# A change to a kernel

A Trainium2 kernel in raw Bass. Each change is traced through the code before it is run; then its result is given, and at the end why.

## The inputs

From the reference program:

~~~python
kernel_name = 'mk_audio_tower_d2_tok_audfeat512_r4_de65a2'
~~~

The reference program's inputs, by name, type and shape:

~~~text
x: float32 [32, 256, 7]
L0_tok_W: float32 [128, 4680]
L0_tok_b: float32 [128]
L0_attn_Wq: float32 [128, 128]
L0_attn_bq: float32 [128]
L0_attn_Wk: float32 [128, 128]
L0_attn_bk: float32 [128]
L0_ffn_Wr: float32 [128, 8]
L0_ffn_br: float32 [8]
L0_ffn_W1: float32 [8, 128, 512]
L0_ffn_b1: float32 [8, 512]
L0_ffn_W2: float32 [8, 512, 128]
L0_ffn_b2: float32 [8, 128]
L1_attn_Wq: float32 [128, 128]
L1_attn_bq: float32 [128]
L1_attn_Wk: float32 [128, 128]
L1_attn_bk: float32 [128]
L1_attn_Wv: float32 [128, 128]
L1_attn_bv: float32 [128]
L1_attn_Wo: float32 [128, 128]
L1_attn_bo: float32 [128]
L1_attn_rel_k: float32 [137, 16]
L1_attn_rel_v: float32 [137, 16]
L1_ffn_gate_w: float32 [64, 128]
L1_ffn_w1: float32 [64, 128, 64]
L1_ffn_w3: float32 [64, 128, 64]
L1_ffn_w2: float32 [64, 64, 128]
L1_ffn_sw1: float32 [128, 128]
L1_ffn_sw3: float32 [128, 128]
L1_ffn_sw2: float32 [128, 128]
~~~

## The kernel

This version passes the check below. Parts that the changes do not touch are left out, as marked.

~~~python
import concourse.bass as bass
from concourse import mybir
from contextlib import ExitStack
import numpy as np
FP32 = mybir.dt.float32
FP32R = mybir.dt.float32r
BF16 = mybir.dt.bfloat16
U32 = mybir.dt.uint32
I32 = mybir.dt.int32
ALU = mybir.AluOpType
ACT = mybir.ActivationFunctionType
AX = mybir.AxisListType
P = 128
B, T, CIN, D = 32, 256, 7, 128
# ... lines 15 to 17 left out
NT = 2 * B
EPS = 1e-5
# ... lines 20 to 79 left out
def signature_tokens(nc, K, h, stats, x_t, step_time, w_main, w_low, tok_b, consts, fuzzy, behind):
# ... lines 81 to 86 left out
    after, upto, ident = K["after"], K["upto"], K["ident"]
    early, late, narrow, c_in = consts
    with Bench(nc, "tok") as m:
# ... lines 90 to 136 left out
        with nc.Block() as block:
# ... lines 138 to 155 left out
            def _(dve):
# ... lines 157 to 216 left out
                def combine(b, s, first=False):
# ... lines 218 to 389 left out
            def _(pe):
# ... lines 391 to 398 left out
                def accumulate(b, s, first=False):
# ... lines 400 to 514 left out
def norm_factors(nc, stats, mean, rstd, stage):
    with Bench(nc, stage) as m:
        spread = m.sb("spread", [P, NT])
        var = m.sb("var", [P, NT])
        vec, var_ready, std_ready = m.sem("vec"), m.sem("var_ready"), m.sem("std_ready")
        mean_e, m2_e, mean_o, m2_o = (stats[:, :, k] for k in (1, 2, 4, 5))
        with nc.Block() as block:
            @block.vector
            def _(dve):
# ... lines 524 to 532 left out
                nc.vector.tensor_scalar(var[:], var[:], EPS, None, ALU.add).then_inc(var_ready, 1)
# ... lines 534 to 536 left out
            def _(act):
                act.wait_ge(var_ready, 1)
                nc.scalar.activation(var[:], var[:], ACT.Sqrt).then_inc(std_ready, 1)
# ... lines 540 to 564 left out
def fuzzy_attention(nc, K, h, mean, rstd, stats, weights, x_slots, no_token, tables, cleared, behind, sent, padded):
# ... lines 566 to 568 left out
    CT = 2 * G
# ... lines 570 to 573 left out
    with Bench(nc, "fuz") as m:
# ... lines 575 to 585 left out
        spread, var, newton, root = (m.sb(n, small) for n in "spread var newton root".split())
        center = m.sb("center", small)
# ... lines 588 to 591 left out
        logits, mask = m.sb("logits", wide), m.sb("mask", wide)
        onehot, first = ring("onehot", wide), ring("first", small)
        both = [m.sb(f"both{j}", wide, BF16) for j in range(2)]
        before, chunk_sum = m.sb("before", [P, E0]), m.sb("chunk_sum", [P, E0])
        before_b = [m.sb(f"before_b{j}", [P, E0], BF16) for j in range(2)]
        best, place = m.sb("best", small), m.sb("place", small)
# ... lines 598 to 620 left out
        with nc.Block(no_gpsimd_drain=True) as block:
# ... lines 622 to 630 left out
            def _(dve):
                def rows(b):
                    if b >= U:
                        dve.wait_ge(out_done, b - U + 1)
                    normalise(nc, x[b % U][:, 0, :], h, mean, rstd, 2 * b)
                    normalise(nc, x[b % U][:, 1, :], h, mean, rstd, 2 * b + 1).then_inc(x_ready, 1)
# ... lines 637 to 643 left out
                def factors(b):
                    r = b % 2
                    dve.wait_ge(e_ready, b + 1)
                    if b >= 2:
                        dve.wait_ge(fall_ready, b - 1)
                        dve.wait_ge(f_ready, b - 1)
                    nc.vector.reciprocal(inv[r][:], total[r][:]).then_inc(inv_ready, 1)
                    dve.wait_ge(inv_ready, b + 1)
                    nc.vector.tensor_scalar(fall_by[r][:], inv[r][:], -1.0, None, ALU.mult).then_inc(by_ready, 1)
# ... lines 653 to 661 left out
                def add(b):
# ... lines 663 to 670 left out
                    last.then_inc(stats_ready, 1)
                link = Chain(dve, vec)
                def normalised(c, k):
                    n = c % NB
                    dve.wait_ge(rstd_ready, c + 1)
# ... lines 676 to 704 left out
                def locate(c):
# ... lines 706 to 720 left out
                def plan(c):
# ... lines 722 to 737 left out
                    link(nc.vector.scalar_tensor_tensor(starts[:], starts[:], -float(P), K["region"][:],
                                                        ALU.mult, ALU.add))
                    link(nc.vector.tensor_reduce(expert_f[:], past[:], AX.X, ALU.add))
                    nc.vector.tensor_scalar(tile_expert[:], expert_f[:], float(E0 - 1), None, ALU.min)
# ... lines 742 to 747 left out
                    nc.vector.scalar_tensor_tensor(tile_at[:], K["tile_no"][:], float(P), at_f[:],
                                                   ALU.mult, ALU.add).then_inc(tables_ready, 1)
                def last_factors():
                    c = N - 1
                    mean_e, m2_e, mean_o, m2_o = (stats[:, c * CT:NT, k] for k in (1, 2, 4, 5))
                    dve.wait_ge(stats_ready, B)
                    dve.wait_ge(rstd_ready, c)
                    dve.wait_ge(y_ready, 2 * c - 2)
                    link(nc.vector.tensor_tensor(spread[:], mean_e, mean_o, ALU.subtract))
                    link(nc.vector.scalar_tensor_tensor(spread[:], spread[:], 0.25, spread[:], ALU.mult, ALU.mult))
                    link(nc.vector.tensor_tensor(var[:], m2_e, m2_o, ALU.add))
                    link(nc.vector.scalar_tensor_tensor(var[:], var[:], 1.0 / D, spread[:], ALU.mult, ALU.add))
                    nc.vector.tensor_scalar(var[:], var[:], EPS, None, ALU.add).then_inc(var_ready, 1)
                    link(nc.vector.tensor_tensor(center[:], mean_e, mean_o, ALU.add))
                    dve.wait_ge(std_ready, 1)
                    link(nc.vector.reciprocal(rstd0[c % 2][:], var[:]))
                    nc.vector.scalar_tensor_tensor(shift0[c % 2][:], center[:], -0.5, rstd0[c % 2][:], ALU.mult, ALU.mult)\
                        .then_inc(rstd_ready, 1)
                def step(b):
                    on(b + 2, maxima)
                    on(b + 1, membership)
                    on(b + 4, rows)
                    on(b + 2, factors)
                    on(b, add)
                    if b == B:
                        last_factors()
                        choose(N - 2)
                        locate(N - 2)
# ... lines 776 to 778 left out
                    chunk(b, 11, lambda c: c == N - 2 or locate(c))
# ... lines 780 to 788 left out
            def _(act):
# ... lines 790 to 800 left out
                def read_turned(b):
                    act.wait_ge(turned, b + 1)
                    if b >= 2:
                        act.wait_ge(qk_done, b - 1)
                    nc.scalar.activation(xT[b % 2][:], turn_ps[:, 0, :], ACT.Copy).then_inc(xT_ready, 1)
# ... lines 806 to 832 left out
                def step(b):
# ... lines 834 to 836 left out
                    on(b + 4, read_turned)
# ... lines 838 to 840 left out
                    if b == B:
                        read_rows(N - 2, 1)
                        act.wait_ge(var_ready, 1)
                        nc.scalar.activation(var[:], var[:], ACT.Sqrt).then_inc(std_ready, 1)
# ... lines 845 to 847 left out
            def _(pool):
                link = Chain(pool, gp)
                def factors0(c):
                    j = c % 2
                    tiles = slice(c * CT, (c + 1) * CT)
                    mean_e, m2_e, mean_o, m2_o = (stats[:, tiles, k] for k in (1, 2, 4, 5))
                    pool.wait_ge(stats_ready, (c + 1) * G)
                    if c >= 2:
                        pool.wait_ge(y_ready, 2 * c - 2)
                    link(nc.gpsimd.tensor_tensor(center[:], mean_e, mean_o, ALU.add))
                    link(nc.gpsimd.tensor_tensor(spread[:], mean_e, mean_o, ALU.subtract))
                    link(nc.gpsimd.tensor_tensor(spread[:], spread[:], spread[:], ALU.mult))
                    link(nc.gpsimd.tensor_scalar(spread[:], spread[:], 0.25, EPS, ALU.mult, ALU.add))
                    link(nc.gpsimd.tensor_tensor(var[:], m2_e, m2_o, ALU.add))
                    link(nc.gpsimd.tensor_scalar(var[:], var[:], 1.0 / D, None, ALU.mult))
                    link(nc.gpsimd.tensor_tensor(var[:], var[:], spread[:], ALU.add))
                    link(nc.gpsimd.tensor_scalar(root[:].bitcast(I32), var[:].bitcast(I32), -0.5, float(0x5f3759df),
                                                 ALU.mult, ALU.add))
                    for k in range(3):
                        link(nc.gpsimd.tensor_tensor(newton[:], root[:], root[:], ALU.mult))
                        link(nc.gpsimd.tensor_tensor(newton[:], newton[:], var[:], ALU.mult))
                        link(nc.gpsimd.tensor_scalar(newton[:], newton[:], -0.5, 1.5, ALU.mult, ALU.add))
                        link(nc.gpsimd.tensor_tensor(root[:] if k < 2 else rstd0[j][:], root[:], newton[:], ALU.mult))
                    link(nc.gpsimd.tensor_tensor(center[:], center[:], rstd0[j][:], ALU.mult))
                    nc.gpsimd.tensor_scalar(shift0[j][:], center[:], -0.5, None, ALU.mult).then_inc(rstd_ready, 1)
# ... lines 873 to 890 left out
            def _(pe):
# ... lines 892 to 905 left out
                def scores(b):
                    r = b % 2
                    pe.wait_ge(qk_ready, b + 1)
                    if b >= 2:
                        pe.wait_ge(e_ready, b - 1)
                    for s in range(2):
                        last = nc.tensor.matmul(score_ps[r][:, s, 0:L], qT[r][:, s * P:(s + 1) * P],
                                                kT[r][:, 0:L], start=True, stop=True)
                    last.then_inc(score_done, 1)
# ... lines 915 to 943 left out
                def route(c):
                    pe.wait_ge(yT_ready, 2 * c + 2)
                    pe.wait_ge(h_ready, min(G * c + 9, B))
                    if c >= 1:
                        pe.wait_ge(both_ready, c)
                    for t in range(CT):
                        last = nc.tensor.matmul(logit_ps[:, t, :], yT[t // G][:, t % G, :], gate_sb[:],
                                                start=True, stop=True)
                    last.then_inc(logit_done, 1)
                def count(c):
# ... lines 954 to 972 left out
                def step(b):
                    on(b + 2, scores)
                    on(b + 3, project)
                    chunk(b, 10, lambda c: c == N - 2 or route(c))
                    chunk(b, 11, lambda c: c == N - 2 or count(c))
# ... lines 978 to 982 left out
                    if b == B:
                        route(N - 2)
                        count(N - 2)
# ... lines 986 to 988 left out
def clear_slots(x_slots, y0_rows, x1_slots, y1_rows, no_token, no_pair, zeros, cleared, cleared1, placed, eng):
    n = PER * AGAIN
    def clear(rows, count, done):
        width = PER * rows.shape[1]
        for r in range(0, count, P * n):
            eng.dma_start(rows[r:r + P * n, :].rearrange("(p k n) d -> p k (n d)", p=P, k=AGAIN),
# ... lines 995 to 1001 left out
def experts_top1(nc, K, x_slots, y0_rows, tile_expert, tile_at, loaded, attention, slots_sent, padded, y_out):
# ... lines 1003 to 1006 left out
    with Bench(nc, "exp0") as m:
# ... lines 1008 to 1027 left out
        with nc.Block(no_gpsimd_drain=True) as block:
# ... lines 1029 to 1068 left out
            def _(dve):
# ... lines 1070 to 1098 left out
                PIECE = 16
                FIRST = 8
                def attention_tables(n):
                    bq, bv, vends, vtab = (attention.sb[k] for k in ("bq", "bv", "value_ends", "value_table"))
                    if n == 0:
                        attention.wait(dve)
                        nc.vector.tensor_scalar(bq[:], bq[:], 1.0 / float(D) ** 0.5, None, ALU.mult)
                    if 0 <= n < 2 * (P // PIECE):
                        t, lo = ((1, 0), (0, 2 * P))[n // (P // PIECE)]
                        rows = slice(lo + n % (P // PIECE) * PIECE, lo + (n % (P // PIECE) + 1) * PIECE)
                        nc.vector.tensor_tensor(vtab[:, rows, :], vtab[:, rows, :],
                                                vends[:, t:t + 1, 0:HD].to_broadcast([P, PIECE, HD]), ALU.subtract)\
# ... lines 1111 to 1120 left out
            def _(act):
                def read_turned(i, j):
                    n = U * i + j
                    act.wait_ge(turned, n + 1)
                    if old(i, j, 2):
                        act.wait_ge(hid_done, n - 1)
                    nc.scalar.activation(xT[j % 2][:], turn_ps[j % 2][:, 0:P], ACT.Copy).then_inc(xT_ready, 1)
# ... lines 1128 to 1136 left out
                def step(i, j):
                    if later(i, j, 2):
                        read_turned(*later(i, j, 2))
# ... lines 1140 to 1186 left out
RB = 2
CT1 = 2 * RB
NC1 = B // RB
# ... lines 1190 to 1206 left out
def attention_weights(bench, w):
    def rows(name):
        return w[name].partition_broadcast(P)
    return Ahead(bench, {
        "wq": ([P, D], w["rel_wq"]), "bq": ([P, 1], w["rel_bq"]),
        "wk": ([P, D], w["rel_wk"]), "bk": ([P, 1], w["rel_bk"]),
        "wv": ([P, D], w["rel_wv"]), "bv": ([P, D], rows("rel_bv")),
        "wo": ([P, D], w["rel_wo"]), "bo": ([P, D], rows("rel_bo")),
        "value_ends": ([P, 2, D], rows("rel_vends")),
# ... lines 1216 to 1218 left out
SG = 8
def relative_attention(nc, K, h, mean, rstd, stats, y0_rows, o_rows, q_rows, weights, x1_slots, xT_rows, placed, y0_out, sent):
    SCALE = 1.0 / float(D) ** 0.5
    ident = K["ident"]
    with Bench(nc, "rel") as m:
# ... lines 1224 to 1260 left out
        center, spread, var, root, newton = (m.sb(n, [P, 2]) for n in "center spread var root newton".split())
        rstd1, shift1 = ([m.sb(f"{n}{j}", [P, 2]) for j in range(2)] for n in ("rstd1_", "shift1_"))
# ... lines 1263 to 1269 left out
        both = [m.sb(f"both{j}", wide, BF16) for j in range(2)]
        before, before_b, chunk_sum = m.sb("before", [P, E1N]), m.sb("before_b", [P, E1N], BF16), m.sb("chunk_sum", [P, E1N])
# ... lines 1272 to 1280 left out
        (stats_ready, gp, rstd_ready, rows_ready, rows_turned, route_read, logit_done, top_ready, odds_ready, vec, both_ready, count_done,
         work_ready, place_ready, before_ready, share_ready, over_ready) = (m.sem(n) for n in (
             "stats_ready gp rstd_ready rows_ready rows_turned route_read logit_done top_ready odds_ready vec both_ready count_done "
# ... lines 1284 to 1289 left out
        xs = [rows_of[g // 2][:, g % 2 * GP:g % 2 * GP + GP] for g in range(SG)]
# ... lines 1291 to 1297 left out
        xs_in = [m.sem(f"xs_in{g}") for g in range(SG)]
        CH = 8
# ... lines 1300 to 1311 left out
        def chunk_at(bb, lag):
            return (bb - lag) // RB if bb >= lag and (bb - lag) % RB == 0 and (bb - lag) // RB < NC1 else None
        def late(q):
            return q + 2 >= NC1
# ... lines 1316 to 1333 left out
        def locate(engine, eng, link, q):
# ... lines 1335 to 1339 left out
            eng.wait_ge(rows_ready, RB * q + RB)
            eng.wait_ge(place_ready, q + 1)
            link(engine.tensor_scalar(valid[:], place[q % 2][:], float(CAP), None, ALU.is_lt))
            link(engine.tensor_tensor(valid[:], valid[:], K["real"][:, tiles].unsqueeze(1).to_broadcast(small), ALU.mult))
            link(engine.tensor_scalar(row[:], first[q % 2][:], -float(CAP), float(CAP * E1N), ALU.mult, ALU.add))
# ... lines 1345 to 1357 left out
        with nc.Block(no_gpsimd_drain=True) as block:
            @block.sync
            def _(sp):
# ... lines 1361 to 1384 left out
                def keep_turned(b):
                    sp.wait_ge(route_read, b + 1)
# ... lines 1387 to 1395 left out
                def load_shared(half):
                    sp.wait_ge(s_done, NU * (B - 1 + half))
                    for j in range(2):
                        sp.wait_ge(xt_out[j], 16 * SG)
                    sp.wait_ge(qp_ready, B)
                    sp.wait_ge(pv_done, 2 * (B - 1))
                    for g in range(4 * half, 4 * half + 4):
                        sp.dma_start(xs[g], xT_rows[:, g * GP:(g + 1) * GP]).then_inc(xs_in[g], 16)
                for j in range(U0):
                    sp.wait_ge(y0_out[j], 16 * (ST0 // U0))
                for c in range(NCH):
                    sp.dma_start(y_at[c], y0_rows[0:ROWS0, :].rearrange("(p n) d -> p n d", p=P)[:, c * CH:(c + 1) * CH, :])\
                        .then_inc(y_in[c], 16)
                repeat_queries(0, 0)
# ... lines 1410 to 1418 stand in the diff
                for j in range(2):
                    sp.wait_ge(xt_out[j], 16 * B // 2)
            @block.tensor
            def _(pe):
# ... lines 1423 to 1467 left out
                def turn_e(b, u):
# ... lines 1469 to 1473 left out
                    if u == 0 and b > LAG_X:
                        pe.wait_ge(route_read, b - LAG_X)
# ... lines 1476 to 1528 left out
                def turn_x1(b):
                    pe.wait_ge(rows_ready, b + 1)
                    if b >= 1:
                        pe.wait_ge(top_ready, b)
                    if b + LAG_X >= LAG_COUNT:
                        pe.wait_ge(work_ready, (b + LAG_X - LAG_COUNT) // RB + 1)
                    for t in range(2):
                        last = nc.tensor.transpose(to_turn[:, t * P:(t + 1) * P],
                                                   x1[b // RB % NX1][:, 2 * (b % RB) + t, 0, 0:D], ident[:])
                    last.then_inc(rows_turned, 1)
                def logits(b):
                    pe.wait_ge(route_read, b + 1)
                    for t in range(2):
                        last = nc.tensor.matmul(logit_ps[:, t, :], turned1[b % 2][:, t * P:(t + 1) * P],
                                                gate_sb[:], start=True, stop=True, skip_group_check=True)
                    last.then_inc(logit_done, 1)
                def count(q):
# ... lines 1546 to 1555 left out
                def shared_up(g):
                    j = g % 2
                    pe.wait_ge(xs_in[g], 16)
                    if g >= 2:
                        pe.wait_ge(s_added, g - 1)
                    nc.tensor.matmul(p1[j], sw1_sb, xs[g], start=True, stop=True, skip_group_check=True)
                    nc.tensor.matmul(p3[j], sw3_sb, xs[g], start=True, stop=True, skip_group_check=True).then_inc(s_up, 1)
                def shared_down(g):
                    j = g % 2
                    pe.wait_ge(s_hid_ready, g + 1)
                    for t in range(G):
                        last = nc.tensor.matmul(p1[j][:, t * P:(t + 1) * P], s_hid[j][:, t * P:(t + 1) * P], sw2_sb,
                                                start=True, stop=True, skip_group_check=True)
                    last.then_inc(s_down, 1)
                def route(bb, u):
                    if u == 1:
                        if chunk_at(bb, LAG_COUNT) is not None:
                            pe.wait_ge(route_read, min(bb - LAG_X, B))
                            count(chunk_at(bb, LAG_COUNT))
                        if LAG_TOP <= bb < B + LAG_TOP:
                            logits(bb - LAG_TOP)
                    if u == 3 and LAG_X <= bb < B + LAG_X:
                        turn_x1(bb - LAG_X)
                def slot(b, u, r):
# ... lines 1580 to 1590 left out
                    else:
                        shared_up(u - 2)
# ... lines 1593 to 1596 left out
                    if u == 1:
# ... lines 1598 to 1600 left out
                        route(b, u)
# ... lines 1602 to 1609 left out
                    if u == 3:
                        pe.wait_ge(eT_v, NU * b + u + 1)
                        route(b, u)
# ... lines 1613 to 1630 left out
                    position_scores(0, 1, 0)
                def tail():
                    pe.wait_ge(rv_read, NU * B)
                    turn_o(B - 1, 1, last=True)
# ... lines 1635 to 1663 stand in the diff
                def read_x(b):
                    act.wait_ge(xT_done, b + 1)
                    nc.scalar.activation(xT[:], pa, ACT.Copy).then_inc(xT_ready, 1)
                def read_k(b, r):
# ... lines 1668 to 1712 left out
                def read_n(b, s):
                    act.wait_ge(oT_done, 2 * b + s + 1)
                    if s == 1 or after(b, 1):
                        act.wait_ge(out_done, 2 * b + s)
                    nc.scalar.activation(oT[:], pb[:, 0:P], ACT.Copy).then_inc(oT_ready, 1)
                def rows(b):
                    n, t0 = b // RB % NX1, 2 * (b % RB)
                    act.wait_ge(rstd_ready, b + 1)
                    if b // RB >= NX1:
                        act.wait_ge(sent[n], SENT1 * (b // RB // NX1))
                    if b == 0:
                        act.wait_ge(rows_added, NCH)
                    for t in range(2):
                        last = nc.scalar.activation(x1[n][:, t0 + t, :, 0:D],
                                                    h[:, 2 * b + t, :].unsqueeze(1).to_broadcast([P, TOPK1, D]),
                                                    ACT.Identity, bias=shift1[b % 2][:, t:t + 1],
                                                    scale=rstd1[b % 2][:, t:t + 1])
                    last.then_inc(rows_ready, 1)
                def read_turned(b):
                    act.wait_ge(rows_turned, b + 1)
                    if b >= 2:
                        act.wait_ge(xt_out[b % 2], 16 * (b // 2))
                    nc.scalar.activation(turned1[b % 2][:], to_turn, ACT.Copy).then_inc(route_read, 1)
                def read_odds(q):
                    act.wait_ge(top_ready, RB * q + RB)
                    if q >= 2:
                        act.wait_ge(over_ready, q - 1)
                    ranked = top[q % 2][:, :, 0:TOPK1].rearrange("p t k -> p k t")
                    if late(q):
                        nc.scalar.activation(odds[q % 2][:], ranked, ACT.Sigmoid).then_inc(odds_ready, 1)
                    else:
                        nc.scalar.activation(odds[q % 2][:], ranked, ACT.Exp, scale=-1.0).then_inc(odds_ready, 1)
                def shared_gate(g):
                    j = g % 2
                    act.wait_ge(s_up, g + 1)
                    if g >= 2:
                        act.wait_ge(s_half_ready, g - 1)
                    nc.scalar.activation(s_gate[j], p1[j], ACT.Sigmoid).then_inc(s_gate_ready, 1)
                def route(bb, u):
                    if u == 1 and LAG_X <= bb < B + LAG_X:
                        rows(bb - LAG_X)
                    if u == 0 and chunk_at(bb, LAG_COUNT) is not None:
                        read_odds(chunk_at(bb, LAG_COUNT))
                    if u == 3 and LAG_X <= bb < B + LAG_X:
                        read_turned(bb - LAG_X)
                def slot(b, u, r):
# ... lines 1759 to 1768 left out
                    if u == 3:
                        route(b, u)
                    if u == 0 and have(b - 1):
                        read_n(b - 1, 0)
                    if u == 0:
                        route(b, u)
                    if u == 2 and have(b - 1):
                        read_n(b - 1, 1)
# ... lines 1777 to 1783 left out
                        read_rv(b, u)
                    if u == 2 and have(b + 2):
                        round_queries(b + 2, r, (0,))
                    if u == 3 and have(b + 2):
# ... lines 1788 to 1795 stand in the diff
                    nc.scalar.activation(warm[:], K["ident"][:, 0:1], ACT.Exp)
                    for b in range(2):
                        read_x(b)
                        read_k(b, b)
# ... lines 1800 to 1802 left out
                        round_queries(b, b, range(4) if b == 0 else (0,))
                    exps(0, 0)
                    round_queries(1, 1, (1, 2, 3))
                    act.wait_ge(rows_added, 5)
# ... lines 1807 to 1826 stand in the diff
                for r in range(2):
                    for k in range(2):
                        nc.gpsimd.memset(q_head[r][k][:].bitcast(FP32), 0.0).then_inc(zeroed, 1)
                link = Chain(pool, gp)
                def factors(b):
                    j = b % 2
                    mean_e, m2_e, mean_o, m2_o = (stats[:, 2 * b:2 * b + 2, k] for k in (1, 2, 4, 5))
                    pool.wait_ge(stats_ready, 2 * b + 2)
                    if b >= 1:
                        pool.wait_ge(rstd_ready, b)
                    if b >= 2:
                        pool.wait_ge(rows_ready, b - 1)
                    link(nc.gpsimd.tensor_tensor(center[:], mean_e, mean_o, ALU.add))
                    link(nc.gpsimd.tensor_tensor(spread[:], mean_e, mean_o, ALU.subtract))
                    link(nc.gpsimd.tensor_tensor(spread[:], spread[:], spread[:], ALU.mult))
                    link(nc.gpsimd.tensor_scalar(spread[:], spread[:], 0.25, EPS, ALU.mult, ALU.add))
                    link(nc.gpsimd.tensor_tensor(var[:], m2_e, m2_o, ALU.add))
                    link(nc.gpsimd.tensor_scalar(var[:], var[:], 1.0 / D, None, ALU.mult))
                    link(nc.gpsimd.tensor_tensor(var[:], var[:], spread[:], ALU.add))
                    link(nc.gpsimd.tensor_scalar(root[:].bitcast(I32), var[:].bitcast(I32), -0.5, float(0x5f3759df),
                                                 ALU.mult, ALU.add))
                    for k in range(3):
                        link(nc.gpsimd.tensor_tensor(newton[:], root[:], root[:], ALU.mult))
                        link(nc.gpsimd.tensor_tensor(newton[:], newton[:], var[:], ALU.mult))
                        link(nc.gpsimd.tensor_scalar(newton[:], newton[:], -0.5, 1.5, ALU.mult, ALU.add))
                        link(nc.gpsimd.tensor_tensor(root[:] if k < 2 else rstd1[j][:], root[:], newton[:], ALU.mult))
                    link(nc.gpsimd.tensor_tensor(center[:], center[:], rstd1[j][:], ALU.mult))
                    nc.gpsimd.tensor_scalar(shift1[j][:], center[:], -0.5, None, ALU.mult).then_inc(rstd_ready, 1)
# ... lines 1855 to 1866 left out
                def norm_rest(lo, hi):
                    mean_e, m2_e, mean_o, m2_o = (stats[:, lo:hi, k] for k in (1, 2, 4, 5))
                    spread_r, var_r, root_r, newton_r = (b[:, lo - CH:hi - CH] for b in (spread_n, var_n, root_n, newton_n))
                    pool.wait_ge(rows_stats, hi // CH)
                    link(nc.gpsimd.tensor_tensor(newton_r, mean_e, mean_o, ALU.add))
                    nc.gpsimd.tensor_scalar(mean[:, lo:hi], newton_r, 0.5, None, ALU.mult)
                    link(nc.gpsimd.tensor_tensor(spread_r, mean_e, mean_o, ALU.subtract))
                    link(nc.gpsimd.tensor_tensor(spread_r, spread_r, spread_r, ALU.mult))
                    link(nc.gpsimd.tensor_scalar(spread_r, spread_r, 0.25, EPS, ALU.mult, ALU.add))
                    link(nc.gpsimd.tensor_tensor(var_r, m2_e, m2_o, ALU.add))
                    link(nc.gpsimd.tensor_scalar(var_r, var_r, 1.0 / D, None, ALU.mult))
                    link(nc.gpsimd.tensor_tensor(var_r, var_r, spread_r, ALU.add))
                    link(nc.gpsimd.tensor_scalar(root_r.bitcast(I32), var_r.bitcast(I32), -0.5, float(0x5f3759df),
# ... lines 1880 to 1901 left out
                pool.wait_ge(placed, 16)
                for b in range(B):
                    if have(b + 2):
                        add_bias(b + 2)
# ... lines 1906 to 1915 stand in the diff
            def _(dve):
                def add_rows(c):
                    hc = h[:, c * CH:(c + 1) * CH, :]
                    dve.wait_ge(y_in[c], 16)
                    nc.vector.tensor_tensor(hc, hc, y_at[c], ALU.add).then_inc(rows_added, 1)
                def stats_of_rows(c):
                    dve.wait_ge(rows_added, c + 1)
                    for n in range(c * CH, (c + 1) * CH):
                        last = nc.vector.bn_stats(one_tile(stats, n), one_tile(h, n))
                    last.then_inc(rows_stats, 1)
                def first_rows():
# ... lines 1927 to 1930 left out
                    mean_e, m2_e, mean_o, m2_o = (stats[:, 0:CH, k] for k in (1, 2, 4, 5))
                    first(nc.vector.tensor_tensor(spread_f[:], mean_e, mean_o, ALU.subtract))
                    first(nc.vector.scalar_tensor_tensor(spread_f[:], spread_f[:], 0.25, spread_f[:],
                                                         ALU.mult, ALU.mult))
                    first(nc.vector.tensor_tensor(var_f[:], m2_e, m2_o, ALU.add))
                    first(nc.vector.scalar_tensor_tensor(var_f[:], var_f[:], 1.0 / D, spread_f[:],
                                                         ALU.mult, ALU.add))
                    nc.vector.tensor_scalar(var_f[:], var_f[:], EPS, None, ALU.add).then_inc(var_ready, 1)
                    first(nc.vector.tensor_tensor(mean[:, 0:CH], mean_e, mean_o, ALU.add))
# ... lines 1940 to 1951 left out
                def keys_remainder(b, r):
# ... lines 1953 to 1955 left out
                    nc.vector.scalar_tensor_tensor(k_p[r][1][:], pa, bk_sb[:], k_p[r][0][:].bitcast(FP32),
                                                   ALU.add, ALU.subtract).then_inc(kl_ready, 1)
                def queries_rest(b):
                    dve.wait_ge(q_ready, b + 1)
                    nc.vector.tensor_tensor(qT_l[:], qT[:], qT_h[:].bitcast(FP32), ALU.subtract).then_inc(rest_ready, 1)
# ... lines 1961 to 2003 left out
                def combine(b, s):
# ... lines 2005 to 2018 left out
                def add_out(b, s):
                    j = 2 * b + s
                    dve.wait_ge(out_done, j + 1)
                    hb = one_tile(h, j)
                    dve.wait_ge(bo_ready, b + 1)
                    nc.vector.tensor_tensor(hb, hb, pb[:, P:2 * P], ALU.add).then_inc(h_ready, 1)
                    dve.wait_ge(h_ready, j + 1)
                    nc.vector.bn_stats(one_tile(stats, j), hb).then_inc(stats_ready, 1)
                link = Chain(dve, vec)
                rank = rank_b[:].unsqueeze(1).to_broadcast(wide)
                def best(b):
                    q, t0 = b // RB, 2 * (b % RB)
# ... lines 2031 to 2043 left out
                def choose_first(q):
                    j = q % 2
                    dve.wait_ge(top_ready, RB * q + RB)
                    if q >= 2:
                        dve.wait_ge(share_ready, q - 1)
                    link(nc.vector.tensor_scalar(first[j][:].rearrange("p k t -> p t k"), top_at[j][:, :, 0:TOPK1],
                                                 -1.0, float(E1N), ALU.mult, ALU.add))
                    link(nc.vector.tensor_tensor(first_real[:], first[j][:], K["real"][:, CT1 * q:CT1 * q + CT1]
                                                 .unsqueeze(1).to_broadcast(small), ALU.mult))
                    link(equal(q, 0))
                def choose_second(q):
                    if q >= 1:
                        dve.wait_ge(before_ready, q)
                    if q >= 1:
                        dve.wait_ge(count_done, q)
                    nc.vector.tensor_copy(before_b[:], before[:])
                    link(equal(q, 1))
                    nc.vector.tensor_tensor(both[q % 2][:], onehot[0][:], onehot[1][:], ALU.add).then_inc(both_ready, 1)
                def weigh(q):
                    dve.wait_ge(count_done, q + 1)
                    for k in range(TOPK1):
                        last = nc.vector.tensor_tensor(work[k][:], onehot[k][:], count_ps, ALU.mult)
                    last.then_inc(work_ready, 1)
                def places(q):
                    dve.wait_ge(work_ready, q + 1)
                    if q >= 2:
                        dve.wait_ge(share_ready, q - 1)
                    for k in range(TOPK1):
                        last = nc.vector.tensor_reduce(place[q % 2][:, k], work[k][:], AX.X, ALU.add)
                    last.then_inc(place_ready, 1)
                def scores(q):
# ... lines 2075 to 2079 left out
                        link(nc.vector.tensor_scalar(sig[:], odds[q % 2][:], 1.0, None, ALU.add))
                        link(nc.vector.reciprocal(sig[:], sig[:]))
                    link(nc.vector.tensor_tensor(sums[:], of[:, 0], of[:, 1], ALU.add))
                    link(nc.vector.tensor_scalar(sums[:], sums[:], 1e-20, None, ALU.add))
                    nc.vector.reciprocal(over[:], sums[:]).then_inc(over_ready, 1)
# ... lines 2085 to 2090 stand in the diff
                    if g >= 2:
                        dve.wait_ge(s_down, g - 1)
                    nc.vector.tensor_tensor(s_half[j], s_gate[j], p1[j], ALU.mult).then_inc(s_half_ready, 1)
                    dve.wait_ge(s_half_ready, g + 1)
                    nc.vector.tensor_tensor(s_hid[j], s_half[j], p3[j], ALU.mult).then_inc(s_hid_ready, 1)
                def shared_add(g):
                    dve.wait_ge(s_down, g + 1)
                    ht = h[:, g * G:(g + 1) * G, :]
                    nc.vector.tensor_tensor(ht, ht, p1[g % 2].rearrange("p (t d) -> p t d", t=G), ALU.add)\
                        .then_inc(s_added, 1)
                def route(bb, u):
                    if u == 1:
                        if LAG_TOP <= bb < B + LAG_TOP:
                            best(bb - LAG_TOP)
                        if chunk_at(bb, LAG_COUNT) is not None:
                            weigh(chunk_at(bb, LAG_COUNT))
                    if u == 2:
                        if chunk_at(bb, LAG_CHOOSE) is not None:
                            choose_first(chunk_at(bb, LAG_CHOOSE))
                        if chunk_at(bb, LAG_COUNT) is not None:
                            places(chunk_at(bb, LAG_COUNT))
                            scores(chunk_at(bb, LAG_COUNT))
                    if u == 3:
                        if chunk_at(bb, LAG_CHOOSE) is not None:
                            choose_second(chunk_at(bb, LAG_CHOOSE))
                        if chunk_at(bb, LAG_COUNT) is not None:
                            accumulate(chunk_at(bb, LAG_COUNT))
                def slot(b, u, r):
# ... lines 2119 to 2130 left out
                    if u == 1:
                        if have(b - 1):
                            add_out(b - 1, 0)
                        route(b, u)
                        if have(b - 1):
                            combine(b - 1, 1)
# ... lines 2137 to 2144 left out
                    if u == 3:
                        if have(b - 1):
                            add_out(b - 1, 1)
                        combine(b, 0)
# ... lines 2149 to 2151 left out
                    if u >= 2:
                        route(b, u)
# ... lines 2154 to 2159 left out
                def head():
# ... lines 2161 to 2178 left out
                    position_queries(0, 0)
                    add_rows(4)
                    maxima(0, 0)
                    queries_rest(1)
# ... lines 2183 to 2221 stand in the diff
    RT = 2 * CAP // P
    N = E1N // 2
    U = U1
    steps = Steps(N, U)
# ... lines 2226 to 2234 left out
    with Bench(nc, "exp1") as m:
# ... lines 2236 to 2258 left out
        with nc.Block(no_gpsimd_drain=True) as block:
            @block.sync
            def _(sp):
# ... lines 2262 to 2270 left out
                def load_shared(i, k):
                    g = SG + U // 4 * i + k
                    sp.dma_start(xs[k][:], xT_rows[:, bass.ds(g * G * P, G * P)]).then_inc(xs_in[k], 16)
                def step(i, j):
                    if later(i, j, 0) and later(i, j, U):
# ... lines 2276 to 2278 left out
                        if j % 4 == 1:
                            sp.wait_ge(s_up, U // 4 * i + j // 4 + 1)
                            load_shared(i + 1, j // 4)
# ... lines 2282 to 2284 left out
                for j in range(NX1):
                    sp.wait_ge(slots1_sent[j], 16 * CT1 * TOPK1 * len(range(j, NC1, NX1)))
# ... lines 2287 to 2290 left out
                load_shared(0, 0)
                for j in range(AHEAD, U):
                    load_x(0, j)
                    load_weights(0, j)
                    if j % 4 == 1:
                        load_shared(0, j // 4)
# ... lines 2297 to 2314 left out
            def _(pe):
# ... lines 2316 to 2349 left out
                def shared_up(i, k):
                    g = U // 4 * i + k
                    if old(i, 4 * k, 4):
                        pe.wait_ge(s_added, g)
                    else:
                        pe.wait_ge(sw_in, 48)
                    pe.wait_ge(xs_in[k], 16 * i + 16)
                    nc.tensor.matmul(p1[:].rearrange(flat), sw1_sb[:], xs[k][:], start=True, stop=True)
                    nc.tensor.matmul(p3[:].rearrange(flat), sw3_sb[:], xs[k][:], start=True, stop=True).then_inc(s_up, 1)
                def shared_down(i, k):
                    g = U // 4 * i + k
                    pe.wait_ge(s_hid_ready, g + 1)
                    for t in range(G):
                        last = nc.tensor.matmul(p1[:, t, :], s_hid[:, t * P:(t + 1) * P], sw2_sb[:],
                                                start=True, stop=True)
                    last.then_inc(s_done, 1)
                def step(i, j):
# ... lines 2367 to 2372 left out
                    group(i, j, 0, shared_up)
                    group(i, j, 2, shared_down)
                run(nc.tensor, step, 2)
            @block.scalar
            def _(act):
                def read_turned(i, j):
                    n = U * i + j
                    act.wait_ge(turned, n + 1)
                    if old(i, j, 2):
                        act.wait_ge(up_done, n - 1)
                    nc.scalar.activation(xT[j % 2][:], turn_ps[j % 2][:], ACT.Copy).then_inc(xT_ready, 1)
# ... lines 2384 to 2399 left out
                def shared_gate(i, k):
                    g = U // 4 * i + k
                    act.wait_ge(s_up, g + 1)
                    if old(i, 4 * k, 4):
                        act.wait_ge(s_half_ready, g)
                    nc.scalar.activation(s_gate[:], p1[:].rearrange(flat), ACT.Sigmoid).then_inc(s_gate_ready, 1)
                def step(i, j):
                    if later(i, j, 2):
                        read_turned(*later(i, j, 2))
# ... lines 2409 to 2412 left out
                    group(i, j, 0, shared_gate)
                run(nc.scalar, step, 2)
            @block.vector
            def _(dve):
# ... lines 2417 to 2436 left out
                def shared_hidden(i, k):
                    g = U // 4 * i + k
                    dve.wait_ge(s_gate_ready, g + 1)
                    if old(i, 4 * k, 4):
                        dve.wait_ge(s_done, g)
                    nc.vector.tensor_tensor(s_half[:], s_gate[:], p1[:].rearrange(flat), ALU.mult)\
                        .then_inc(s_half_ready, 1)
                    dve.wait_ge(s_half_ready, g + 1)
                    nc.vector.tensor_tensor(s_hid[:], s_half[:], p3[:].rearrange(flat), ALU.mult)\
                        .then_inc(s_hid_ready, 1)
                def shared_add(i, k):
                    g = U // 4 * i + k
                    dve.wait_ge(s_done, g + 1)
                    ht = h[:, bass.ds((SG + g) * G, G), :]
                    nc.vector.tensor_tensor(ht, ht, p1[:], ALU.add).then_inc(s_added, 1)
                def step(i, j):
# ... lines 2453 to 2456 left out
                    group(i, j, 1, shared_hidden)
                    group(i, j, 3, shared_add)
                run(nc.vector, step, 1)
def add_pairs(nc, h, y1_rows, out, y1_out):
    CH = 8
# ... lines 2462 to 2517 left out
def await_cleared(nc, cleared, count):
    with nc.Block() as block:
        @block.sync
        def _(sp):
            sp.wait_ge(cleared, 16 * count)
# ... lines 2523 to 2526 left out
    after = (col > p).astype(f)
# ... lines 2528 to 2608 left out
def build(nc, t, w, out):
# ... lines 2610 to 2617 left out
    with Bench(nc, "all") as m:
        h = m.sb("h", [P, NT, D])
        stats, mean, rstd = m.sb("stats", [P, NT, 6]), m.sb("mean", [P, NT]), m.sb("rstd", [P, NT])
# ... lines 2621 to 2628 left out
        with Bench(nc, "early") as early:
# ... lines 2630 to 2632 left out
            signature_tokens(nc, K, h, stats, w["x_t"], w["step_time"], w["w_main"], w["w_low"], w["tok_b"], consts, fuzzy,
                             lambda sp: clear_slots(x_slots, y0_rows, x1_slots, y1_rows, w["no_token"], w["no_pair"],
                                                    zeros, cleared, cleared1, placed, sp))
            norm_factors(nc, stats, mean, rstd, "norm0")
        with Bench(nc, "attn") as attn:
            attention = attention_weights(attn, w)
            with Bench(nc, "moe0") as q:
# ... lines 2640 to 2644 left out
                fuzzy_attention(nc, K, h, mean, rstd, stats, fuzzy, x_slots, w["no_token"], tables, cleared, behind, slots_sent,
                                padded)
                experts_top1(nc, K, x_slots, y0_rows, tables[0], tables[1], experts0, attention, slots_sent, padded, y0_out)
            relative_attention(nc, K, h, mean, rstd, stats, y0_rows, o_rows, q_rows, attention, x1_slots,
# ... lines 2649 to 2667 left out
~~~

## The check

Each version is built for the chip and then run in the instruction-level simulator with its race detector on. The run must end, and the outputs must be finite and agree with the reference within bounds. A version can fail by a data race, a semaphore race, a deadlock, NaN or inf, wrong values, a read of memory that it has not written, or a refusal by the build. The simulator fills memory that was never written with NaN and refuses most reads of bytes that still belong to an earlier tile.

## Change 1, to the kernel above

~~~diff
--- before.py
+++ after.py
@@ -1410,9 +1410,10 @@
                 repeat_queries(1, 1)
                 for b in range(B):
                     step(b, b % 2)
-                    if b >= B - 2:
-                        load_shared(b - (B - 2))
+                    if b == B - 2:
+                        load_shared(0)
                 turn_rows(B - 1, 1)
+                load_shared(1)
                 for b in range(B - LAG_X - 1, B):
                     keep_turned(b)
                 sp.wait_ge(rv_in, 16 * 2 * B)
@@ -1635,29 +1636,24 @@
                     turn_n(B - 1, 0)
                     project_out(B - 1, 0)
                     pe.wait_ge(ot_read, 2 * B)
-                    route(B, 1)
-                    shared_down(0)
+                    logits(B - 3)
+                    turn_x1(B - 2)
+                    count(NC1 - 2)
+                    logits(B - 2)
                     pe.wait_ge(h_ready, 2 * B - 1)
                     turn_n(B - 1, 1)
                     project_out(B - 1, 1)
+                    turn_x1(B - 1)
+                    logits(B - 1)
+                    shared_down(0)
+                    count(NC1 - 1)
                     shared_down(1)
                     shared_up(2)
-                    route(B, 3)
                     shared_up(3)
-                    route(B + 1, 1)
-                    shared_down(2)
-                    route(B + 1, 3)
-                    shared_up(4)
-                    shared_down(3)
-                    route(B + 2, 1)
-                    shared_up(5)
-                    shared_down(4)
-                    route(B + 3, 1)
-                    shared_up(6)
-                    shared_down(5)
-                    shared_up(7)
-                    shared_down(6)
-                    shared_down(7)
+                    for g in range(2, SG):
+                        shared_down(g)
+                        if g + 2 < SG:
+                            shared_up(g + 2)
                 run(slot, head, tail)
             @block.scalar
             def _(act):
@@ -1788,8 +1784,6 @@
                         round_queries(b + 2, r, (1, 2, 3))
                     if u == 1:
                         route(b, u)
-                    if b == B - 1 and u == 3:
-                        shared_gate(0)
                 def head():
                     act.wait_ge(var_ready, 1)
                     nc.scalar.activation(var_f[:], var_f[:], ACT.Sqrt).then_inc(std_ready, 1)
@@ -1807,20 +1801,17 @@
                 def tail():
                     read_o(B - 1, 1)
                     read_n(B - 1, 0)
+                    shared_gate(0)
+                    read_odds(NC1 - 2)
+                    rows(B - 2)
+                    read_turned(B - 2)
+                    read_n(B - 1, 1)
                     shared_gate(1)
-                    read_n(B - 1, 1)
-                    route(B, 1)
-                    shared_gate(2)
-                    route(B, 3)
-                    route(B + 1, 0)
-                    shared_gate(3)
-                    route(B + 1, 1)
-                    route(B + 1, 3)
-                    shared_gate(4)
-                    shared_gate(5)
-                    route(B + 3, 0)
-                    shared_gate(6)
-                    shared_gate(7)
+                    rows(B - 1)
+                    read_turned(B - 1)
+                    read_odds(NC1 - 1)
+                    for g in range(2, SG):
+                        shared_gate(g)
                 run(slot, head, tail)
             @block.gpsimd
             def _(pool):
@@ -1906,10 +1897,12 @@
                     q = chunk_at(b, LAG_CHOOSE)
                     if q is not None:
                         locate(nc.gpsimd, pool, link, q)
-                    factors(b)
+                    if b < B - RB:
+                        factors(b)
                     half = b - LAG_CHOOSE
                     if half >= 0:
                         send(half // RB, range(2 * (half % RB), 2 * (half % RB) + 2), NU * (b + 2) + 2)
+                locate(nc.gpsimd, pool, link, NC1 - 2)
                 for q in range(NC1 - 2, NC1):
                     send(q)
             @block.vector
@@ -2085,6 +2078,27 @@
                 def accumulate(q):
                     link(nc.vector.tensor_reduce(chunk_sum[:], both[q % 2][:].rearrange("p t e -> p e t"), AX.X, ALU.add))
                     nc.vector.tensor_tensor(before[:], before[:], chunk_sum[:], ALU.add).then_inc(before_ready, 1)
+                def late_factors(b):
+                    j = b % 2
+                    mean_e, m2_e, mean_o, m2_o = (stats[:, 2 * b:2 * b + 2, k] for k in (1, 2, 4, 5))
+                    dve.wait_ge(stats_ready, 2 * b + 2)
+                    dve.wait_ge(rstd_ready, b)
+                    dve.wait_ge(rows_ready, b - 1)
+                    link(nc.vector.tensor_tensor(center[:], mean_e, mean_o, ALU.add))
+                    link(nc.vector.tensor_tensor(spread[:], mean_e, mean_o, ALU.subtract))
+                    link(nc.vector.scalar_tensor_tensor(spread[:], spread[:], 0.25, spread[:], ALU.mult, ALU.mult))
+                    link(nc.vector.tensor_tensor(var[:], m2_e, m2_o, ALU.add))
+                    link(nc.vector.tensor_scalar(var[:], var[:], 1.0 / D, EPS, ALU.mult, ALU.add))
+                    link(nc.vector.tensor_tensor(var[:], var[:], spread[:], ALU.add))
+                    link(nc.vector.tensor_scalar(root[:].bitcast(I32), var[:].bitcast(I32), -0.5, float(0x5f3759df),
+                                                 ALU.mult, ALU.add))
+                    for k in range(3):
+                        link(nc.vector.tensor_tensor(newton[:], root[:], root[:], ALU.mult))
+                        link(nc.vector.scalar_tensor_tensor(newton[:], newton[:], -0.5, var[:], ALU.mult, ALU.mult))
+                        link(nc.vector.scalar_tensor_tensor(root[:] if k < 2 else rstd1[j][:], newton[:], 1.5, root[:],
+                                                            ALU.add, ALU.mult))
+                    nc.vector.scalar_tensor_tensor(shift1[j][:], center[:], -0.5, rstd1[j][:], ALU.mult, ALU.mult)\
+                        .then_inc(rstd_ready, 1)
                 def shared_hidden(g):
                     j = g % 2
                     dve.wait_ge(s_gate_ready, g + 1)
@@ -2183,39 +2197,36 @@
                     queries_remainder(1, 1, (0,))
                     read_x(2)
                 def tail():
+                    late_factors(B - 2)
                     read_ot(B - 1, 1)
+                    best(B - 3)
+                    choose_first(NC1 - 2)
+                    choose_second(NC1 - 2)
                     add_out(B - 1, 0)
+                    combine(B - 1, 1)
+                    weigh(NC1 - 2)
+                    places(NC1 - 2)
+                    scores(NC1 - 2)
+                    best(B - 2)
+                    add_out(B - 1, 1)
+                    late_factors(B - 1)
                     shared_hidden(0)
-                    route(B, 1)
+                    accumulate(NC1 - 2)
+                    best(B - 1)
+                    choose_first(NC1 - 1)
+                    choose_second(NC1 - 1)
                     shared_hidden(1)
-                    combine(B - 1, 1)
+                    weigh(NC1 - 1)
+                    places(NC1 - 1)
+                    scores(NC1 - 1)
+                    locate(nc.vector, dve, link, NC1 - 1)
                     shared_add(0)
-                    add_out(B - 1, 1)
                     shared_add(1)
-                    route(B, 2)
-                    route(B, 3)
-                    shared_hidden(2)
-                    route(B + 1, 1)
-                    shared_add(2)
-                    shared_hidden(3)
-                    route(B + 1, 2)
-                    locate(nc.vector, dve, link, NC1 - 2)
-                    route(B + 1, 3)
-                    shared_add(3)
-                    route(B + 2, 1)
-                    route(B + 2, 2)
-                    route(B + 2, 3)
-                    shared_hidden(4)
-                    shared_add(4)
-                    shared_hidden(5)
-                    route(B + 3, 1)
-                    route(B + 3, 2)
-                    locate(nc.vector, dve, link, NC1 - 1)
-                    shared_add(5)
-                    shared_hidden(6)
-                    shared_add(6)
-                    shared_hidden(7)
-                    shared_add(7)
+                    for g in range(2, SG, 2):
+                        shared_hidden(g)
+                        shared_hidden(g + 1)
+                        shared_add(g)
+                        shared_add(g + 1)
                 run(slot, head, tail)
 def experts_top2(nc, K, h, x1_slots, y1_rows, xT_rows, w13, w2, sw1, sw3, sw2, slots1_sent, y_out):
     ident = K["ident"]
~~~

### Trace

1. Hunks in order.
- SP: `load_shared(0)` stays at b = 30; `load_shared(1)` moves behind `turn_rows(B - 1, 1)`. It touches xs[0..7], xs_in, s_done, xt_out, qp_ready and pv_done.
- PE tail: the `route(...)` calls become bare `logits`, `turn_x1` and `count`, with a new interleaving. It touches logit_ps, to_turn, count_ps, p1, p3, route_read, rows_turned, logit_done and count_done.
- ACT slot: `shared_gate(0)` leaves slot (31, 3).
- ACT tail: direct calls for read_odds, rows, read_turned and the gates.
- Pool: factors only for b < 30; `locate(14)` is added after the loop.
- DVE: new `late_factors(b)` on center, spread, var, root, newton, rstd1 and shift1.
- DVE tail: new order; locate(14) leaves, locate(15) stays.

2. Constants. The LAG values are defined in left-out lines. The replaced calls imply LAG_X = 2 (`route(B,3)` becomes `turn_x1(30)`) and LAG_TOP = 3 (`route(B,1)` becomes `logits(29)`). The old `read_odds` at B+1 and B+3 for chunks 14 and 15 give LAG_COUNT = 5. NC1 = 16, NU = 4.

3. SP. `load_shared(0)` waits s_done 124, xt_out 128 each, qp_ready 32 and pv_done 62; the second waits s_done 128. Slot (31, 2..3) on PE runs `shared_up(u - 2)`, which needs xs_in[0] and xs_in[1], both from half 0. The first use of half 1 is `shared_up(4)`, late in the PE tail. Moving the second load later closes no cycle in the printed lines.

4. Can `late_factors(30)` collide with the Pool's scratch? It waits stats_ready 62, rstd_ready 30 and rows_ready 29. rstd_ready 30 is the last instruction of Pool `factors(29)`, which follows that call's linked chain. rows_ready 29 means rows(28) has read rstd1[0] and shift1[0]. For b = 31: stats_ready 64 comes from add_out(31,1), placed just before; rstd_ready 31 is DVE's own; rows_ready 30 frees slot 1. The increments 1..30 (Pool) and 31..32 (DVE) are ordered by `dve.wait_ge(rstd_ready, b)`. Closed.

5. Arithmetic: spread = 0.25·d², var = m2/D + EPS + spread, newton = -0.5·root²·var, root = (newton + 1.5)·root. This matches the Pool form. Operands are SBUF fp32 `[P, 2]` tiles, with int32 bitcasts for the seed. Each dependent step is linked, which the Trainium skill's warning about same-engine read after write on VectorE requires. shift1 reads rstd1 after a link. Legal and equal.

6. Pool. `locate(14)` waits rows_ready 30 and place_ready 15. DVE `locate(15)` writes the same `valid` and `row`. Previously locate(13) on Pool was followed by factors(30), whose rstd_ready fed rows(30) and then best(30), ahead of DVE's locate(14). Now no rstd_ready follows locate(14). An ordering would have to come from share_ready or a similar wait in `scores` or `locate`; those lines are left out. Undecided, and not used for the verdict.

7. Deadlock walk.
- DVE: late_factors(30), read_ot, best(29) needs logits(29); PE issues it after ot_read 64. choose_first(14) needs share_ready 13, from an earlier locate. choose_second(14) needs before_ready 14 and count_done 14, both reached in slot 31.
- PE: turn_x1(30) needs rows_ready 31. ACT gives it after shared_gate(0) (s_up 1) and read_odds(14) (top_ready 30). It also needs work_ready (30+2-5)//2+1 = 14, reached.
- count(14) follows choose_second(14). logits(30) needs route_read 31, which ACT gives after rows_turned 31.
- h_ready 63 comes from add_out(31,0), then project_out(31,1), add_out(31,1), late_factors(31), rows(31), turn_x1(31), logits(31).
- shared_down(0) needs s_hid_ready 1, issued before best(31). count(15) needs choose_second(15). shared_up(2) needs s_added 1, after locate(15). For g = 2, 4, 6 the pairs up, gate, hidden, down, add advance alternately.
No cycle appears.

8. Which PSUM bank do the routing tiles use? Their allocations are left out, but the printed waits bear on it. `turn_x1` writes to_turn and waits `top_ready, b`, which says DVE has finished reading logit_ps, and `work_ready, ...`, which says DVE has finished reading count_ps. `route` on PE puts `pe.wait_ge(route_read, min(bb - LAG_X, B))` before `count`, meaning ACT has finished reading to_turn. Neither wait supplies an input of the instruction behind it. They fit one bank (or overlapping bytes) holding to_turn, logit_ps and count_ps. `logits` and `count` also carry no wait against each other in `route`.

9. What did the old tail do for count(14)? `route(B + 1, 1)`, bb = 33, waited route_read min(31, 32) = 31, then ran count(14), then logits(30). Thus ACT's read_turned(30) had completed before count(14) wrote.
New PE sequence: `logits(B - 3)`, `turn_x1(B - 2)`, `count(NC1 - 2)`, `logits(B - 2)`. The wait lived in `route`, not in the printed part of `count`, and was dropped with the call. After turn_x1(30) raises rows_turned to 31, ACT starts `activation(turned1[0], to_turn)` while PE may issue count(14). Its natural input is both_ready 15, from choose_second(14), which DVE runs after best(29), independently of read_turned(30). Nothing printed orders count's write against ACT's read of to_turn.

10. Is there a second gap, in weigh? In the old DVE `route(bb, 1)`, best(30) came before weigh(14). best consumes logits(30), issued after count(14), so by weigh's read of count_ps PE had finished writing logit_ps.
New DVE order: choose_second(14), add_out(31,0), combine(31,1), `weigh(14)`, places, scores, then best(30). weigh(14) waits only count_done 15. PE right behind count(14) runs logits(30), waiting only route_read 31. DVE can read count_ps while PE writes logit_ps. The wait in turn_x1(31), work_ready 15, comes too late to cover this.
The chunk-15 half differs: logits(31) precedes count(15), and best(31) precedes choose_second(15), so count(15) is ordered behind read_turned(31) and best(31).

11. The Trainium skill, page on PSUM, says any two different engines on one bank and 32-partition quadrant at once raise a collision, even at disjoint columns. to_turn and logit_ps span all 128 partitions, as does the x1 token tile, so quadrants do not separate them. If the bytes overlapped, it would be a plain read/write race, the same class.

12. Weighing. late_factors closes on its three waits, and no cycle was found. The dropped route_read wait before count(14), and the reordered weigh(14) against logits(30), leave PSUM accesses of different engines unordered in what appears to be one bank. The residual doubt is the hidden allocation and the hidden body of `count`. The forecast is a race report at chunk 14 in the tail.

Verdict before the run: it fails with a data race (chance of passing: 17 in 100).

### Result

The version failed with a data race.

~~~text
PsumBankConflict: PSUM bank conflict (core 0): Activation READ(rel_t_ps) and the earlier PE WRITE(rel_t_ps) both use PSUM bank 5, partitions 0-31, and nothing orders them: the earlier instruction is PE instruction #13467 and engine Activation is only synchronized with PE instructions through #13462.
Prior Instruction I-24781 :  PE Matmult out=[dt.float32@rel_t_ps_set+768:[[1024, 128], [1, 256]]] in=[dt.bfloat16@rel_before_b_set:[[64, 128], [0, 4], [1, 64]], dt.bfloat16@all_k_ones_b_set:[[128, 128], [1, 128]]] start_tensor_calc=False stop_tensor_calc=True tile_size=(128, 128) tile_position=(0, 0)  update:S[rel_count_done]++1
Current Instruction I-27729 : ACT Activation wait:S[rel_xt_out0]>=240 out=[dt.float32@rel_turned1_0_set:[[256, 128], [1, 256]]] in=[dt.float32@rel_t_ps_set+512:[[1024, 128], [1, 256]], 0, 1, 0] func=ActivationFunctionType.Copy  update:S[rel_route_read]++1
~~~

## Trying a fix

Step 9 found this fault. PE instruction #13467, which raises rel_count_done, is `count(NC1 - 2)`; the Activation read of rel_t_ps+512, waiting for rel_xt_out0 at 240, is `read_turned(30)`. The lost wait is route_read 31. Step 10's `weigh(14)` against `logits(30)` needs a work_ready 15 wait too.

~~~diff
--- before.py
+++ after.py
@@ -1639,5 +1639,7 @@
                     logits(B - 3)
                     turn_x1(B - 2)
+                    pe.wait_ge(route_read, B - 1)
                     count(NC1 - 2)
+                    pe.wait_ge(work_ready, NC1 - 1)
                     logits(B - 2)
                     pe.wait_ge(h_ready, 2 * B - 1)
~~~

Count 31 arrives only once read_turned(30) has finished, and turn_x1(30) is already issued, so no cycle arises. Count 15 comes from weigh(14), whose printed predecessors need only work issued earlier on PE; it holds logits(30) back until count_ps is read. The residual risk is locate(14) on Pool against locate(15) on VectorE over `valid` and `row`; a wait on share_ready in the left-out lines of `scores` likely orders them. Another hidden bank sharing is less likely. Chance of passing: 80 in 100.

The patched version passed the check.

The pass confirms that the two waits together clear the race; neither was tested alone, and the patched version was not run on a chip. The patch cures the fault. The `work_ready` wait rests on an inferred place for `logit_ps`, and gives up overlap of `logits(30)` and `turn_n(31, 1)` with `weigh(14)`. "need only work issued earlier on PE" is false: `late_factors(30)` also waits for Pool's rstd_ready 30 and ACT's rows_ready 29.

## Why change 1 failed

The deciding rule is in the message, and in the Trainium skill's PSUM page: different engines on one bank and quadrant must not overlap, even on disjoint bytes. Before change 1, the wait in PE's `route` ordered `count(14)`, and `best(30)` ahead of `weigh(14)` ordered the second pair. The page says a chip raises `PSUM_COLLISION` and colliding reads return wrong data, so a chip is harmed if the two overlap in time (not run).

The trace in hindsight. Step 9 decided it: it names the wait value, the call that carried it and the reported pair. Step 8 inferred the shared bank from waits, since the allocation is left out; the message settles it for `to_turn` and the `count` output, but not for `logit_ps`. The `top_ready` wait in `turn_x1` also protects reuse of `logit_ps` itself, so it is weak evidence of a shared bank. Step 10's second gap is closed in the patched version by the `work_ready` wait; whether it would have been reported alone is not run. Step 6 rested on left-out lines; the patched version keeps that locate order and passed, so the race detector found no unordered pair there, though the lines that order the two are not printed.

To carry over. When a scheduling helper is replaced by direct calls to its parts, list every wait that stood in the helper itself and check that each still precedes its instruction or that another wait gives the same order, as the `route_read` wait in `logits(31)` does for `count(15)`; where calls change places, check also what the old order guaranteed. For PSUM, compare accesses by bank and quadrant, even where the bytes are disjoint.
